# A change to a kernel

A Trainium2 kernel in Tile. Each change is traced through the code before it is run; then its result is given, and at the end why.

## The reference

~~~python
import numpy as np
import jax
import jax.numpy as jnp
def _softmax(x, axis=-1):
    return jax.nn.softmax(x, axis=axis)
def _gelu(x):
    return jax.nn.gelu(x, approximate=True)
def _silu(x):
    return jax.nn.silu(x)
def _sigmoid(x):
    return jax.nn.sigmoid(x)
def _layernorm(x, axis=-1, eps=1e-05):
    m = jnp.mean(x, axis=axis, keepdims=True)
    v = jnp.var(x, axis=axis, keepdims=True)
    return (x - m) / jnp.sqrt(v + eps)
def _scatter_add(tgt, idx, src, axis=0):
    return tgt.at[idx].add(src)
def _segment_sum(src, seg, n):
    return jax.ops.segment_sum(src, seg, n)
kernel_name = 'mk_cond_resid_d2_seqx_r4_6b2098'
def setup_inputs(seed: int=0):
    np.random.seed(seed)
    _w = jnp.asarray
    def _rec_inputs():
        import jax
        import jax.numpy as jnp
        _rk = jax.random.key(seed)
        x = -0.0003929 + 0.9999 * jax.random.normal(jax.random.fold_in(_rk, 1), (128, 64, 256), jnp.float32)
        _lenS = 64 - jax.random.randint(jax.random.fold_in(_rk, 7), (128,), 0, max(1, 64 // 4) + 1, jnp.int32)
        _lenS2 = 64 - jax.random.randint(jax.random.fold_in(_rk, 8), (128,), 0, max(1, 64 // 4) + 1, jnp.int32)
        itok_B_0_2 = jax.random.randint(jax.random.fold_in(_rk, 11), (128,), 0, 3, jnp.int32)
        condB_zX = jax.random.uniform(jax.random.fold_in(_rk, 12), (128,), jnp.float32, 0.0, 0.983423)
        condB_zY = jax.random.uniform(jax.random.fold_in(_rk, 13), (128,), jnp.float32, 0.0, 0.979075)
        condB_zR = jax.random.uniform(jax.random.fold_in(_rk, 14), (128,), jnp.float32, 0.0, 0.9968)
        return (x, itok_B_0_2, condB_zX, condB_zY, condB_zR)
    x, itok_B_0_2, condB_zX, condB_zY, condB_zR = _rec_inputs()
    def _L0_cond_setup():
        import jax, jax.numpy as jnp
        import numpy as np
        B, S, D, F, E = (8, 512, 256, 1024, 5)
        def _dense(x, wi_, wo_):
            return jax.nn.relu(x @ wi_) @ wo_
        key = jax.random.key(seed)
        ks = jax.random.split(key, 9)
        sc = 0.02
        return {'hidden_states': jax.random.normal(ks[0], (B, S, D), jnp.float32), 'type_label': jax.random.randint(ks[1], (B,), 0, E, jnp.int32), 'wi': jax.random.normal(ks[2], (E, D, F), jnp.float32) * sc, 'wo': jax.random.normal(ks[3], (E, F, D), jnp.float32) * sc, 'swi': jax.random.normal(ks[4], (2, D, F), jnp.float32) * sc, 'swo': jax.random.normal(ks[5], (2, F, D), jnp.float32) * sc, 'g1': jax.random.normal(ks[6], (3 * D, D), jnp.float32) * sc, 'g2': jax.random.normal(ks[7], (D, 3), jnp.float32) * sc}
    _L0_cond_all = _L0_cond_setup()
    _L0_cond_in = {k: v for k, v in _L0_cond_all.items() if k in ('wi', 'wo', 'swi', 'swo', 'g1', 'g2')}
    del _L0_cond_all
    def _L1_cond_setup():
        import jax, jax.numpy as jnp
        import numpy as np
        key = jax.random.key(seed)
        k1, k2, k3, k4 = jax.random.split(key, 4)
        B, H, W = (64, 256, 256)
        return {'y': jax.random.uniform(k1, (B, H, W), dtype=jnp.float32), 'zX': jax.random.uniform(k2, (B, 1), dtype=jnp.float32), 'zY': jax.random.uniform(k3, (B, 1), dtype=jnp.float32), 'zR': jax.random.uniform(k4, (B, 1), dtype=jnp.float32), 'dx': 1, 'dy': 1}
    _L1_cond_all = _L1_cond_setup()
    _L1_cond_in = {k: v for k, v in _L1_cond_all.items() if k in ()}
    del _L1_cond_all
    return {'x': x, 'itok_B_0_2': itok_B_0_2, 'condB_zX': condB_zX, 'condB_zY': condB_zY, 'condB_zR': condB_zR, 'L0_cond_wi': _L0_cond_in['wi'], 'L0_cond_wo': _L0_cond_in['wo'], 'L0_cond_swi': _L0_cond_in['swi'], 'L0_cond_swo': _L0_cond_in['swo'], 'L0_cond_g1': _L0_cond_in['g1'], 'L0_cond_g2': _L0_cond_in['g2']}
def reference(x, itok_B_0_2, condB_zX, condB_zY, condB_zR, L0_cond_wi, L0_cond_wo, L0_cond_swi, L0_cond_swo, L0_cond_g1, L0_cond_g2):
    import jax
    import jax.numpy as jnp
    def _L0_cond_ref(hidden_states, type_label, wi, wo, swi, swo, g1, g2):
        import jax, jax.numpy as jnp
        import numpy as np
        B, S, D, F, E = (8, 512, 256, 1024, 5)
        def _dense(x, wi_, wo_):
            return jax.nn.relu(x @ wi_) @ wo_
        x = hidden_states
        s0 = _dense(x, swi[0], swo[0])
        s1 = _dense(x, swi[1], swo[1])
        wi_sel = wi[type_label]
        wo_sel = wo[type_label]
        h = jax.nn.relu(jnp.einsum('bsd,bdf->bsf', x, wi_sel))
        eo = jnp.einsum('bsf,bfd->bsd', h, wo_sel)
        gate_in = jnp.concatenate([eo[:, 0], s0[:, 0], s1[:, 0]], axis=-1)
        w = jax.nn.softmax(jax.nn.relu(gate_in @ g1) @ g2, axis=-1)
        w = w[:, :, None, None]
        return eo * w[:, 0] + s0 * w[:, 1] + s1 * w[:, 2]
    def _L1_cond_ref(y, zX, zY, zR, dx, dy):
        import jax, jax.numpy as jnp
        import numpy as np
        yp_x = jnp.pad(y, ((0, 0), (0, 0), (1, 1)), mode='reflect')
        lap_x = (yp_x[:, :, :-2] - 2.0 * y + yp_x[:, :, 2:]) / (dx * dx)
        yp_y = jnp.pad(y, ((0, 0), (1, 1), (0, 0)), mode='reflect')
        lap_y = (yp_y[:, :-2, :] - 2.0 * y + yp_y[:, 2:, :]) / (dy * dy)
        du_dt = zX[:, :, None] * lap_x + zY[:, :, None] * lap_y + zR[:, :, None] * y * (1.0 - y)
        return du_dt
    x = x + _L0_cond_ref(x, itok_B_0_2, L0_cond_wi, L0_cond_wo, L0_cond_swi, L0_cond_swo, L0_cond_g1, L0_cond_g2)
    x = x + _L1_cond_ref(x, condB_zX[:, None], condB_zY[:, None], condB_zR[:, None], 1, 1)
    return x
_drawn_inputs = setup_inputs
def setup_inputs(seed=0):
    import zlib
    import numpy as np
    out = dict(_drawn_inputs(seed))
    spreads = {}
    factors = {'L0_cond_g1': 8.0, 'L0_cond_g2': 8.0}
    for name, (base, spread) in spreads.items():
        noise = np.random.default_rng([zlib.crc32(name.encode()), seed]).standard_normal(out[name].shape)
        drawn = base * np.exp(spread * noise) if base else spread * noise
        out[name] = jnp.asarray(drawn.astype(out[name].dtype))
    for name, factor in factors.items():
        out[name] = (out[name] * factor).astype(out[name].dtype)
    return out
~~~

## The kernel

This version passes the check below. Parts that the changes do not touch are left out, as marked.

~~~python
from contextlib import ExitStack
import concourse.bass as bass
import concourse.tile as tile
from concourse import mybir
from concourse._compat import with_exitstack
from concourse.masks import make_identity
F32 = mybir.dt.float32
F32R = mybir.dt.float32r
I32 = mybir.dt.int32
AF = mybir.ActivationFunctionType
ALU = mybir.AluOpType
AX = mybir.AxisListType
SP = mybir.EngineType.SP
P = 128
B, S, D, F = 128, 64, 256, 1024
NE = 5
NF = F // P
NQ = NF // 2
NB = 4
NU = B // NB + NE * (NB - 1) // NB
NSLOT = NU * NB
NQUAD = (B // NB - 3 * NE + 3) // 4
NPAIR = (B // NB - NE + 2) // 2
NBIG = NPAIR - 2 * NQUAD
NSURE = B // NB + 1 - 2 * NPAIR
HALF = NBIG - 1
UH = 2 * NPAIR + NSURE - 1
GROUPS = [(2 * NB * g, 2 * NB) for g in range(2 * NQUAD, NPAIR)] + [(u * NB, NB) for u in range(2 * NPAIR, UH)]
GROUPS.insert(HALF, (UH * NB, NB // 2))
NRUN = len(GROUPS)
GROUPS += [(u * NB, NB) for u in range(UH, NU)]
NG = len(GROUPS)
ST = 4
NT = S // ST
NP = NT // 2
N = ST * B
LAG = 2
EI = 100
NWARM = 8
# ... lines 40 to 42 left out
def cond_resid_kernel(ctx: ExitStack, tc: tile.TileContext, xg, xs, xn, itok, z, we, ws, g1, g2, out):
    nc = tc.nc
    const = ctx.enter_context(tc.tile_pool(name="const", bufs=1))
    wpool = ctx.enter_context(tc.tile_pool(name="wpool", bufs=8))
    win = ctx.enter_context(tc.tile_pool(name="win", bufs=2))
    pool4 = ctx.enter_context(tc.tile_pool(name="pool4", bufs=25))
    small = ctx.enter_context(tc.tile_pool(name="small", bufs=16))
    opool = ctx.enter_context(tc.tile_pool(name="opool", bufs=4))
    ppool = ctx.enter_context(tc.tile_pool(name="ppool", bufs=6, space=bass.MemoryType.PSUM))
    pseed = ctx.enter_context(tc.tile_pool(name="pseed", bufs=2, space=bass.MemoryType.PSUM))
    dram = ctx.enter_context(tc.tile_pool(name="dram", bufs=1, space=bass.MemoryType.DRAM))
    eo_d = dram.tile([NSLOT * NT, ST * D], F32, name="eo_d")
    sh_d = dram.tile([4, P, ST * D], F32, name="sh_d")
    wo_d = [dram.tile([P, 2 * 2 * D], F32, name=f"wo_d{i}") for i in range(2 * NQ)]
    wi_d = [dram.tile([P, 2, 7, P], F32, name=f"wi_d{i}") for i in range(2 * NQ)]
    def psum(name):
        return ppool.tile([P, 512], F32, tag="ps", name=name)
    def seeded(name):
        return pseed.tile([P, 512], F32, tag="pb", name=name)
    def slot4(name, dtype=F32R):
        return pool4.tile([P, 2, 512], dtype, tag="t4", name=name)
    def slot2(name, dtype=F32):
        return small.tile([P, 512], dtype, tag="s2", name=name)
    def mm(out_ap, lhsT, rhs, start, stop):
        tc.keep_in_program_order(
            nc.tensor.matmul(out_ap, lhsT=lhsT, rhs=rhs, start=start, stop=stop, skip_group_check=True)
        )
    class Ordered:
        on = False
        def __init__(self, engine):
            self.engine = engine
        def __getattr__(self, name):
            call = getattr(self.engine, name)
            def keep(*args, **kwargs):
                ins = call(*args, **kwargs)
                return tc.keep_in_program_order(ins) if Ordered.on else ins
            return keep
    vec, act, gps = (Ordered(engine) for engine in (nc.vector, nc.scalar, nc.gpsimd))
    def in_order(on):
        Ordered.on = on
    def dma(dst, src):
        tc.keep_in_program_order(nc.sync.dma_start(dst, src))
    def split(dst_hi, dst_lo, src, lo_eng):
        act.activation(dst_hi, src, AF.Copy)
        lo_eng.tensor_tensor(dst_lo, src, dst_hi.bitcast(F32), ALU.subtract)
    wsr, wop, wip = {}, {}, {}
    def load_ws(u, c0=0, c1=512):
        if u not in wsr:
            wsr[u] = slot4(f"wsr{u}", F32)
        e, q = divmod(u, NQ)
        dma(wsr[u][:, :, c0:c1], ws[e, :, 2 * q : 2 * q + 2, c0:c1])
    def slotw(name, shape, dtype):
        return wpool.tile(shape, dtype, tag="wo", name=name)
    def load_raw(u, src):
        wsr[u] = slotw(f"wsr{u}", [P, 2, 512], F32)
        dma(wsr[u], src)
    def split_wo(u):
        wop[u] = slotw(f"wo{u}", [P, 2, 2, D], F32R)
        split(wop[u][:, :, 0, :], wop[u][:, :, 1, :], wsr[u][:, :, 256:512], vec)
    def flat_wo(u):
        return wop[u].rearrange("p a b c -> p (a b c)").bitcast(F32)
    def keep_wo(u):
        dma(wo_d[u], flat_wo(u))
    def load_wo(u):
        wop[u] = slotw(f"wo{u}", [P, 2, 2, D], F32R)
        dma(flat_wo(u), wo_d[u])
    wsum = {}
    def sum_wi(u, eng):
        r = wsr[u]
        s = wsum[u] = slot2(f"wsum{u}")
        s1, s2, s3, s4 = (s[:, i * P : (i + 1) * P] for i in range(4))
        a11, a12, a21, a22 = (r[:, i, j * P : (j + 1) * P] for i in range(2) for j in range(2))
        eng.tensor_tensor(s1, a21, a22, ALU.add)
        eng.tensor_tensor(s2, s1, a11, ALU.subtract)
        eng.tensor_tensor(s3, a11, a21, ALU.subtract)
        eng.tensor_tensor(s4, a12, s2, ALU.subtract)
    def split_wi(u, parts=(0, 1)):
        r = wsr[u]
        if 0 in parts:
            wip[u] = win.tile([P, 2, 7, P], F32R, tag="w", name=f"wi{u}")
        w, a22 = wip[u], r[:, 1, P : 2 * P]
        blocks = ((A11, A22, r[:, 0, 0:256]), (A22, S1, a22)), ((S1, S4 + 1, wsum[u]),)
        for part in parts:
            for b0, b1, src in blocks[part]:
                dst = w[:, :, b0:b1, :].rearrange("p h b c -> p h (b c)")
                split(dst[:, 0, :], dst[:, 1, :], src, vec)
    def keep_wi(u):
        dma(wi_d[u], wip[u].bitcast(F32))
    def load_wi(n, q):
        u = (n % 2) * NQ + q
        w = win.tile([P, 2, 7, P], F32R, tag="w", name=f"wi{n}_{q}")
        dma(w.bitcast(F32), wi_d[u])
        wip[n * NQ + q] = w
    xraw, xop, xsum = {}, {}, {}
    def load_x(p, order=((0, 0), (1, 0), (0, 1), (1, 1))):
        for k, l in order:
            xraw[p, k, l] = slot2(f"xr{p}_{k}{l}")
            dma(xraw[p, k, l], xs[2 * p + l, :, k, :])
    def by_batch(ap):
        return ap.rearrange("p (j s) -> p j s", s=S)
    def sum_x(p, i, eng):
        b11, b12, b21, b22 = (xraw[p, k, l] for k in range(2) for l in range(2))
        like = by_batch if p >= EI else (lambda ap: ap)
        x = xsum[p, i] = slot2(f"xt{p}_{i}")
        a, b = {
            T1: lambda: (b12, b11),
            T2: lambda: (b22, like(xsum[p, T1])),
            T3: lambda: (b22, b12),
            T4: lambda: (b21, like(xsum[p, T2])),
        }[i]()
        eng.tensor_tensor(like(x), a, b, ALU.subtract)
    def split_x(p, i, eng):
        src = {B11: (0, 0), B21: (1, 0), B22: (1, 1)}
        src = xraw[(p,) + src[i]] if i in src else xsum[p, i]
        x = xop[p, i] = slot4(f"x{p}_{i}")
        like = by_batch if p >= EI and i in (B11, B21, B22) else (lambda ap: ap)
        split(like(x[:, 0, :]), like(x[:, 1, :]), src, eng)
    def behind(first, dst, load):
        gps.tensor_copy(dst[..., 0:1], first[..., 0:1])
        load()
    def load_ws_behind(first, u, c0, c1):
        if u not in wsr:
            wsr[u] = slot4(f"wsr{u}", F32)
        behind(first, wsr[u][:, 0, c0:c1], lambda: load_ws(u, c0, c1))
# ... lines 167 to 179 left out
    idle = small.tile([P, 512], mybir.dt.bfloat16, tag="s2", name="idle")
# ... lines 181 to 185 left out
    it_i = const.tile([P, 1], I32, name="it_i")
    nc.gpsimd.dma_start(it_i, itok)
    zt = const.tile([P, 3], F32, name="zt")
    g1t = opool.tile([P, ST + 2, D], F32, tag="yb", name="g1t")
    g2t = const.tile([P, 2, 3], F32, name="g2t")
    ident = const.tile([P, P], F32, name="ident")
    tab = const.tile([1, NSLOT + NU + 1], I32, name="tab")
    gidx = const.tile([P, NT], I32, name="gidx")
    gone = const.tile([P, 1], I32, name="gone")
    def order_batches():
        make_identity(nc, ident)
        tri = const.tile([P, P], F32, name="tri")
# ... lines 198 to 201 left out
        ones = const.tile([P, P], F32, name="ones")
        gps.memset(ones, 1.0)
        tables = slot2("below"), slot2("part")
        below, part = (t[:, 0 : 16 * NE * NE].rearrange("p (a b) -> p a b", b=4 * NE) for t in tables)
# ... lines 206 to 210 left out
        io_i = const.tile([P, NSLOT], I32, name="io_i")
        gps.iota(io_i, pattern=[[1, NSLOT]], base=0, channel_multiplier=0)
        io = const.tile([P, NSLOT], F32, name="io")
        vec.tensor_copy(io, io_i)
        bc_i = const.tile([P, 1], I32, name="bc_i")
        gps.iota(bc_i, pattern=[[0, 1]], base=0, channel_multiplier=1)
        bc = const.tile([P, 1], F32, name="bc")
        vec.tensor_copy(bc, bc_i)
        it = const.tile([P, 1], F32, name="it")
        vec.tensor_copy(it, it_i)
        vec.tensor_scalar(it, it, 0.0, float(NE - 1), ALU.max, ALU.min)
        oh = const.tile([P, NE], F32, name="oh")
# ... lines 223 to 227 left out
        rank = const.tile([P, NE], F32, name="rank")
        vec.tensor_copy(rank, pm[:, 0:NE])
        cnt = const.tile([P, NE], I32, name="cnt")
        vec.tensor_scalar(cnt, pm[:, NE : 2 * NE], float(NB - 1), None, ALU.add)
        cntb = const.tile([P, NE], I32, name="cntb")
        vec.tensor_scalar(cntb, cnt, -NB, None, ALU.bitwise_and)
        size = const.tile([P, 4, NE], F32, name="size")
        upto = const.tile([P, 4, NE], F32, name="upto")
# ... lines 236 to 248 left out
        base = const.tile([P, 4 * NE + 1], F32, name="base")
        vec.memset(base[:, 0:1], 0.0)
        vec.tensor_reduce(base[:, 1:], part, AX.X, ALU.add)
        shift = const.tile([P, 4, NE], F32, name="shift")
# ... lines 253 to 257 left out
        inside = const.tile([P, 3, NE], F32, name="inside")
# ... lines 259 to 263 left out
        slot = const.tile([P, 1], F32, name="slot")
        vec.tensor_reduce(slot, rank, AX.X, ALU.add)
        gf = const.tile([P, NT], F32, name="gf")
        slot16 = const.tile([P, 1], F32, name="slot16")
# ... lines 268 to 271 left out
        own = const.tile([P, NSLOT], F32, name="own")
# ... lines 273 to 276 left out
        ge = [const.tile([1, NU], F32, name=f"ge{i}") for i in range(4)]
        gt = const.tile([1, NU], F32, name="gt")
# ... lines 279 to 298 left out
    def clear_spare():
        zero = pool4.tile([P, ST * D], F32, tag="t4", name="zero")
        gps.memset(zero, 0.0)
        r0, r1 = UH * NB * NT, NSLOT * NT
        for r in range(r0, r1, P):
            n = min(P, r1 - r)
            dma(eo_d[r : r + n, :], zero[:n, :])
    graw, gw, gxr, gx, gval = {}, {}, {}, {}, {}
    spare = {}
    def own(g, key, make):
        if g < NRUN:
            return make()
        if key not in spare:
            spare[key] = make()
        return spare[key]
    def group_tile(g, shape, dtype, name):
        pool, tag = (pool4, "t4") if GROUPS[g][1] > NB else (small, "s2")
        return own(g, name, lambda: pool.tile(shape, dtype, tag=tag, name=f"{name}{g}"))
    def load_batches(s0, n, dst):
        for j0 in range(0, n, NB):
            _, vals = nc.values_load_multi_w_load_instructions(
                tab[0:1, s0 + j0 : s0 + j0 + NB], engines=(SP,), min_val=0, max_val=B - 1,
                skip_runtime_bounds_check_because="the table's entries are bounded on the chip",
            )
            for j in range(min(NB, n)):
                dma(dst(j0 + j), xg[bass.ds(vals[j], 1), :, :].rearrange("o p k -> p (o k)"))
    def load_group_x(g):
        s0, n = GROUPS[g]
        xr = gxr[g] = group_tile(g, [P, n, 2 * S], F32, "gxr")
        load_batches(s0, n, lambda j: xr[:, j, :])
    def expert_of(slot):
        u = slot // NB
        return nc.values_load(
            tab[0:1, NSLOT + u : NSLOT + u + 1], engines=(SP,), min_val=0, max_val=NE - 1,
            skip_runtime_bounds_check_because="the table's entries are bounded on the chip",
        )
    def group_expert(g):
        gval[g] = expert_of(GROUPS[g][0])
    def load_fours(n):
        s0 = (n - EI) * 4 * NB
        gval[n] = expert_of(s0)
        if n == EI:
            load_we(n, 0)
        xr = [opool.tile([P, ST + 2, D], F32, tag="yb", name=f"xr{n}_{l}") for l in range(2)]
        xr = [t.rearrange("p r d -> p (r d)")[:, 0 : 4 * S * NB].rearrange("p (j c) -> p j c", c=2 * S) for t in xr]
        load_batches(s0, 4 * NB, lambda j: xr[j // (2 * NB)][:, j % (2 * NB), :])
        for k in range(2):
            for l in range(2):
                xraw[n, k, l] = xr[l][:, :, k * S : (k + 1) * S]
    def load_we(n, q):
        load_raw(n * NQ + q, we[bass.ds(gval[n], 1), :, 2 * q : 2 * q + 2, :].rearrange("o p f c -> p (o f) c"))
    def load_group_w(g):
        group_expert(g)
        for h in range(NQ):
            r = own(g, ("raw", h), lambda: slot4(f"gwr{g}_{h}", F32))
            dma(r, we[bass.ds(gval[g], 1), :, 2 * h : 2 * h + 2, :].rearrange("o p f c -> p (o f) c"))
            graw[g, 2 * h], graw[g, 2 * h + 1] = r[:, 0, :], r[:, 1, :]
    def load_group(g):
        load_group_w(g)
        load_group_x(g)
    def load_first_group():
        load_group_x(0)
        group_expert(0)
        for f in range(NF):
            graw[0, f] = slot2(f"gwr0_{f}")
            dma(graw[0, f], we[bass.ds(gval[0], 1), :, f, :].rearrange("o p c -> p (o c)"))
    def split_group_x(g):
        hi = group_tile(g, [P, 2, GROUPS[g][1], S], F32R, "gxh")
        lo = group_tile(g, [P, 2, GROUPS[g][1], S], F32R, "gxl")
        src = gxr.pop(g).rearrange("p j (k s) -> p k j s", k=2)
        act.activation(hi, src, AF.Copy)
        gps.tensor_tensor(lo, src, hi.bitcast(F32), ALU.subtract)
        gx[g] = (hi.rearrange("p k j s -> p k (j s)"), lo.rearrange("p k j s -> p k (j s)"))
    def split_group_w(g, f):
        w = own(g, ("w", f), lambda: slot4(f"gw{g}_{f}"))
        split(w[:, 0, :], w[:, 1, :], graw[g, f], vec)
        gw[g, f] = w
    eot, yb, sh = {}, {}, {}
    wgt = const.tile([P, 3], F32, name="wgt")
    cz = const.tile([P, 3], F32, name="cz")
    gate_in = {}
    def gather(dst, src, idx):
        nc.gpsimd.indirect_dma_start(
            out=dst, out_offset=None, in_=src, in_offset=bass.IndirectOffsetOnAxis(ap=idx, axis=0)
        )
    def load_eo(t):
        eot[t] = pool4.tile([P, ST * D], F32, tag="t4", name=f"eo{t}")
        gather(eot[t], eo_d[:, :], gidx[:, t : t + 1])
    def load_y(t):
        yb[t] = opool.tile([P, ST + 2, D], F32, tag="yb", name=f"yb{t}")
        dma(yb[t][:, 2:, :], xn[:, t * ST : (t + 1) * ST, :])
    def load_gate():
        eog = small.tile([P, D], F32, tag="s2", name="eog")
        gather(eog, eo_d.rearrange("r (s d) -> (r s) d", d=D)[:, :], gone)
        gate_in["eo"] = eog
    def load_sh(t):
        for j in range(2):
            sh[t, j] = pool4.tile([P, ST, D], F32, tag="t4", name=f"sh{t}_{j}")
            dma(sh[t, j].rearrange("p s d -> p (s d)"), sh_d[2 * t + j])
    def load_row():
        row = gate_in["row"] = small.tile([P, 2, D], F32, tag="s2", name="row")
        for j in range(2):
            dma(row[:, j, :], sh_d[j, :, 0:D])
    def gate_shared():
        g = gate_in["s"] = small.tile([P, 4, P], F32, tag="s2", name="gis")
        pt = psum("pt_s")
        for i in range(4):
            tc.keep_in_program_order(
                nc.tensor.transpose(
                    pt[:, i * P : (i + 1) * P], gate_in["row"][:, i // 2, (i % 2) * P : (i % 2 + 1) * P], ident
                )
            )
        vec.tensor_copy(g.rearrange("p i c -> p (i c)"), pt)
    def gate_expert():
        g = gate_in["e"] = small.tile([P, 2, P], F32, tag="s2", name="gie")
        pt = psum("pt_e")
        for i in range(2):
            tc.keep_in_program_order(
                nc.tensor.transpose(pt[:, i * P : (i + 1) * P], gate_in["eo"][:, i * P : (i + 1) * P], ident)
            )
        vec.tensor_copy(g.rearrange("p i c -> p (i c)"), pt[:, 0 : 2 * P])
    def gate_hidden(src, blocks, name):
        ph = psum(name)
        for m in range(2):
            for i, block in enumerate(blocks):
                rhs = gate_in[src][:, i, :]
                mm(ph[:, m * P : (m + 1) * P], g1t[:, block, m * P : (m + 1) * P], rhs, i == 0, i == len(blocks) - 1)
        return ph[:, 0 : 2 * P]
    def gate_hidden_s():
        gate_in["hs"] = small.tile([P, 2 * P], F32, tag="s2", name="ghs")
        vec.tensor_copy(gate_in["hs"], gate_hidden("s", range(2, 6), "pgs"))
    def gate_hidden_e():
        gh = gate_in["h"] = small.tile([P, 2, P], F32, tag="s2", name="gh")
        flat = gh.rearrange("p m c -> p (m c)")
        vec.tensor_tensor(flat, gate_hidden("e", range(2), "pge"), gate_in["hs"], ALU.add)
        vec.tensor_scalar(flat, flat, 0.0, None, ALU.max)
    def gate_weights():
# ... lines 436 to 438 left out
        nmx = const.tile([P, 1], F32, name="nmx")
        lg = const.tile([P, 3], F32, name="lg")
# ... lines 441 to 444 left out
        sm = const.tile([P, 1], F32, name="sm")
# ... lines 446 to 448 left out
    def step_factors():
        vec.tensor_add(cz[:, 0:1], zt[:, 0:1], zt[:, 1:2])
        vec.tensor_scalar(cz[:, 0:1], cz[:, 0:1], -2.0, 1.0, ALU.mult, ALU.add)
        vec.tensor_add(cz[:, 0:1], cz[:, 0:1], zt[:, 2:3])
        vec.tensor_scalar(cz[:, 1:2], zt[:, 2:3], -1.0, None, ALU.mult)
        vec.tensor_scalar(cz[:, 2:3], zt[:, 1:2], 2.0, None, ALU.mult)
    def add_y(t, src, j, rows):
        y = yb[t][:, 2 + rows[0] : 2 + rows[-1] + 1, :]
        vec.scalar_tensor_tensor(y, src, wgt[:, j : j + 1], y, ALU.mult, ALU.add)
    def start_y(t, half):
        e = eot[t].rearrange("p (s d) -> p s d", d=D)
        add_y(t, e[:, 2 * half : 2 * half + 2, :], 0, (2 * half, 2 * half + 1))
    def halo(t):
        if t == 0:
            act.activation(yb[0][:, 1:2, :], yb[0][:, 3:4, :], AF.Copy)
        else:
            act.activation(yb[t][:, 0:2, :], yb[t - 1][:, ST : ST + 2, :], AF.Copy)
    dif = {}
    def half_rows(t, half):
        if t == 0:
            return (2, 2) if half == 0 else (4, 1)
        if t == NT - 1:
            return (1, 2) if half == 0 else (3, 1)
        return (1 + 2 * half, 2)
    def edges(dst, c, eng):
        if eng is act:
            act.activation(dst[..., 0 : D : D - 1], c[..., 1 : D - 1 : D - 3], AF.Copy, scale=2.0)
        else:
            eng.tensor_scalar(dst[..., 0 : D : D - 1], c[..., 1 : D - 1 : D - 3], 2.0, None, ALU.mult)
    def diffuse_a(t, half, eng=gps, edge=gps):
        y = yb[t]
        r0, n = half_rows(t, half)
        c = y[:, r0 : r0 + n, :]
        a, b, q = (small.tile([P, 2, D], F32, tag="s2", name=f"l{k}{t}_{r0}") for k in "abq")
        dif[t, half] = a[:, :n, :], b[:, :n, :], q[:, :n, :], c
        act.activation(q[:, :n, :], c, AF.Identity, bias=cz[:, 0:1], scale=cz[:, 1:2])
        eng.tensor_tensor(a[:, :n, 1 : D - 1], c[:, :, 0 : D - 2], c[:, :, 2:D], ALU.add)
        edges(a[:, :n, :], c, edge)
        eng.tensor_tensor(b[:, :n, :], y[:, r0 - 1 : r0 - 1 + n, :], y[:, r0 + 1 : r0 + 1 + n, :], ALU.add)
    def diffuse_b(t, half, step):
        a, b, q, c = dif[t, half]
        if step == 0:
            vec.tensor_mul(q, q, c)
        elif step == 1:
            vec.scalar_tensor_tensor(q, a, zt[:, 0:1], q, ALU.mult, ALU.add)
        else:
            vec.scalar_tensor_tensor(q, b, zt[:, 1:2], q, ALU.mult, ALU.add)
            diffuse_end(t, half)
    def diffuse_end(t, half):
        a, b, q, c = dif.pop((t, half))
        r0, n = half_rows(t, half)
        s0 = ST * t + r0 - 2
        dma(out[:, s0 : s0 + n, :], q)
    ha, hb, accs, late = {}, {}, {}, []
    def tokens(n):
        return n if n >= EI else n // 2
    def product(dst, w, i, x, start, stop):
        for j, (wp, xp) in enumerate(((0, 0), (0, 1), (1, 0))):
            mm(dst, w[:, wp, i, :], x[:, xp, :], start and j == 0, stop and j == 2)
    def hidden(store, key, src):
        h = slot4(f"h{key[0]}_{key[1]}{'ab'[store is hb]}")
        act.activation(h[:, 0, :], src, AF.Relu)
        vec.scalar_tensor_tensor(h[:, 1, :], src, 0.0, h[:, 0, :].bitcast(F32), ALU.max, ALU.subtract)
        store[key] = h
    def run(work):
        for w in work:
            w()
    def finish_late():
        run(late)
        late.clear()
    def unit(n, q, gaps, hooks):
# ... lines 520 to 522 left out
        pa = psum(f"pa{n}_{q}")
        pb = seeded(f"pb{n}_{q}")
        product(pa, w, A11, xop[p, B11], True, False)
        act.activation(pb, pa, AF.Copy)
        finish_late()
        run(gaps[0])
        run(hooks[0])
        product(pb, w, S2, xop[p, T2], False, False)
        product(pa, w, A12, xop[p, B21], False, True)
        u2 = slot2(f"u2_{n}_{q}")
        act.activation(u2, pb, AF.Copy)
        hidden(ha, (n, f), pa)
        run(gaps[1])
        run(hooks[1])
        product(pb, w, S3, xop[p, T3], False, False)
        pd = psum(f"pd{n}_{q}")
        product(pd, w, S1, xop[p, T1], True, False)
        u3 = slot2(f"u3_{n}_{q}")
        act.activation(u3, pb, AF.Copy)
        c22 = slot2(f"c22_{n}_{q}")
        vec.tensor_tensor(c22, pd, u3, ALU.add)
        run(gaps[2])
        run(hooks[2])
        product(pb, w, A22, xop[p, T4], False, True)
        product(pd, w, S4, xop[p, B22], False, True)
        hidden(hb, (n, f + 1), c22)
        hidden(ha, (n, f + 1), pb)
        vec.tensor_tensor(pd, pd, u2, ALU.add)
        late.append(lambda: hidden(hb, (n, f), pd))
        run(hooks[3])
    def plain_weights(u, raw):
        w = slot4(f"wi_plain{u}").rearrange("p h c -> p (h c)").rearrange("p (h f c) -> p h f c", h=2, f=2)
        split(w[:, 0, :, :], w[:, 1, :, :], raw[:, :, 0:256], vec)
        return w
    def plain_tile(n, q, l, w, x, bank, apart=False):
        ps = [bank(f"pu{n}_{q}{l}{f}") for f in range(2)]
        todo = [(k, j, wp, xp) for k in range(2) for j, (wp, xp) in enumerate(((0, 0), (0, 1), (1, 0)))]
        order = [(f, *t) for f in range(2) for t in todo] if apart else [(f, *t) for t in todo for f in range(2)]
        for f, k, j, wp, xp in order:
            mm(ps[f], w[:, wp, f, k * P : (k + 1) * P], x[k][:, xp, :], k + j == 0, k == 1 and j == 2)
        return [lambda f=f: hidden((ha, hb)[l], (n, 2 * q + f), ps[f]) for f in range(2)]
    def plain_units():
        x12 = slot4("x12")
        w = []
        def weights(u):
            w.append(plain_weights(u, wsr[u]))
        def tile(u, l, bank=psum):
            return plain_tile(0, u, l, w[u], (xop[0, B11], xop[0, B21]) if l == 0 else (x12, xop[0, B22]), bank)
        split_x(0, B11, vec)
        weights(0)
# ... lines 573 to 582 left out
        sum_wi(2, gps)
        wide, narrow = tile_a(0, 0)
        run(tile(1, 0))
        run(wide)
# ... lines 587 to 597 left out
    def row_work(n, l, i, fs, wide):
        store = (ha, hb)[l]
        u0 = n * NQ if n >= EI else n % 2 * NQ
        def one(f):
            key = n, l, i
            if key not in accs:
                accs[key] = ppool.tile([P, 2, D], F32, tag="ps", name=f"acc{n}_{l}{i}")
# ... lines 605 to 611 left out
            else:
                mm(accs[key][:, 0, :], h[:, 1, cols], wo[:, 0, :], False, f == NF - 1)
                if f == NF - 1:
                    evacuate(n, l, i)
        return [lambda f=f: one(f) for f in fs]
    def tile_a(n, q):
        fs = (2 * q, 2 * q + 1)
        if n == 2 * NP - 1:
            return [[w for f in fs for i in range(ST) for w in row_work(n, 0, i, (f,), wide)] for wide in (True, False)]
        return [[w for i in range(ST) for w in row_work(n, 0, i, fs, wide)] for wide in (True, False)]
    def tile_b(n, rows, fs=range(NF)):
        return [[w for i in rows for w in row_work(n, 1, i, fs, wide)] for wide in (True, False)]
    def evacuate(n, l, i):
        acc = accs.pop((n, l, i))
        if n >= EI:
            o = small.tile([P, D], F32, tag="s2", name=f"eo{n}_{l}{i}")
            act.activation(o, acc[:, 0, :], AF.Copy)
            vec.tensor_add(o, acc[:, 1, :], o)
            r0 = ((n - EI) * 4 * NB + l * 2 * NB) * S + i * P
            dma(eo_d.rearrange("r (s d) -> (r s) d", d=D)[r0 : r0 + P, :], o)
        elif n < 2:
            if i == 0:
                sh[l, n] = pool4.tile([P, ST, D], F32, tag="t4", name=f"sh{l}_{n}")
# ... lines 635 to 637 left out
            if i == ST - 1:
                dma(sh_d[2 * l + n], sh.pop((l, n)).rearrange("p s d -> p (s d)"))
        else:
            t = n // 2 * 2 + l
            for half in (0,) if n == 2 * NP - 1 else (1, 0):
                add_y(t, acc[:, half, :], 1 + n % 2, (i, i))
    def item(n, before, bg):
        last, first = n == 2 * NP - 1, n == 0
        for q in range(NQ):
            hooks = [bg.get((q, j), []) for j in range(4)]
            if first and q < 2:
                gaps = None
            elif q == 0:
                wide, narrow = before
                gaps = [wide[: len(wide) // 2], wide[len(wide) // 2 :], narrow]
            else:
                wide, narrow = tile_a(n, q - 1)
                gaps = [wide[:5], wide[5:], narrow]
            if first and q == 0:
                plain_units()
            elif last and q == NQ - 1:
                end_unit(n, gaps, hooks)
            elif not first or q > 1:
                unit(n, q, gaps, hooks)
        if last:
            return None
        wide, narrow = tile_a(n, NQ - 1)
        run(row_work(n, 1, 0, range(NF - 2), True))
        finish_late()
        run(wide)
        run(narrow)
        run(bg.get((NQ, 0), []))
        rest = row_work(n, 1, 0, (NF - 2, NF - 1), True)
        w1, _ = tile_b(n, (1,))
        run(rest + w1 + tile_b(n, (0, 1))[1])
        run(bg.get((NQ, 1), []))
        return tile_b(n, (2, 3))
    last_raw, last_op = {}, {}
    def load_last(n):
        q, p = NQ - 1, n // 2
        last_raw["w"] = slot4("w_last", F32)
        dma(last_raw["w"][:, :, 0:256], ws[n % 2, :, 2 * q : 2 * q + 2, 0:256])
        last_raw["x"] = slot2("x_last")
        dma(last_raw["x"], xs[2 * p + 1, :, 0, :])
    def split_last_w(n):
        last_op["w"] = plain_weights("_last", last_raw["w"])
    def split_last_x(n):
        x = last_op["x"] = slot4("x12_last")
        split(x[:, 0, :], x[:, 1, :], last_raw["x"], vec)
    def diagonals():
        d = slot2("diag")
        last_op["d"] = [d[:, i * P : (i + 1) * P] for i in range(3)]
        for dst, f in zip(last_op["d"], (zt[:, 0:1], zt[:, 1:2], cz[:, 2:3])):
            act.activation(dst, ident, AF.Copy, scale=f)
    def end_unit(n, gaps, hooks):
# ... lines 693 to 696 left out
        run(out_a)
        for g in gaps:
            run(g)
        for h in hooks:
            run(h)
        for i in range(ST):
            for wide in (True, False):
                run(row_work(n, 0, i, (2 * q, 2 * q + 1), wide))
        diffuse_a(t - 1, 0, vec, act)
        out_b = plain_tile(n, q, 1, w, (last_op["x"], xop[p, B22]), psum, True)
# ... lines 707 to 726 left out
        qb, qc = (small.tile([P, D], F32, tag="s2", name=f"end_q{k}") for k in "bc")
        lb, lc = (psum(f"lin_{k}")[:, 0:D] for k in "bc")
        def beside(dst, row, stop=False):
            mm(dst[:, 1:D], dx, row[:, 0 : D - 1], False, False)
            mm(dst[:, 0 : D - 1], dx, row[:, 1:D], False, False)
            mm(dst[:, 0 : D : D - 1], dx, row[:, 1 : D - 1 : D - 3], False, stop)
# ... lines 733 to 746 left out
        diffuse_b(t, 1, 2)
        vec.tensor_tensor(qc, lc, qc, ALU.add)
        nc.scalar.dma_start(out[:, S - 1, :], qc)
        vec.tensor_tensor(qb, lb, qb, ALU.add)
        nc.sync.dma_start(out[:, S - 2, :], qb)
    hbuf, gacc, total = {}, {}, []
    def up(g, f):
        w, (xh, xl), cols = gw[g, f], gx[g], GROUPS[g][1] * S
        ps = own(g, ("up", f % 2), lambda: (seeded if f % 2 and cols == 512 else psum)(f"up{g}_{f}"))
        todo = [(k, wp, xx) for k in range(2) for wp, xx in ((0, xh), (0, xl), (1, xh))]
        for i, (k, wp, xx) in enumerate(todo):
            mm(ps[:, :cols], w[:, wp, k * P : (k + 1) * P], xx[:, k, :], i == 0, i == len(todo) - 1)
        hi = own(g, ("h", f), lambda: slot2(f"gh{g}_{f}", F32R))
        lo = slot2(f"gl{g}_{f}", F32R) if cols == 512 else hi[:, 256:512]
        act.activation(hi[:, :cols], ps[:, :cols], AF.Relu)
        vec.scalar_tensor_tensor(
            lo[:, :cols], ps[:, :cols], 0.0, hi[:, :cols].bitcast(F32), ALU.max, ALU.subtract
        )
        hbuf[g, f] = hi, lo
    def down(g, fs):
        w = [gw.pop((g, f)) for f in fs]
        m = GROUPS[g][1] * S // P
        h = [hbuf.pop((g, f)) for f in fs]
        if fs[0] == 0:
            gacc[g] = [
                own(g, ("acc", i), lambda: ppool.tile([P, 2, D], F32, tag="ps", name=f"gacc{g}_{i}")) for i in range(m)
            ]
        for i in range(m):
            for j, f in enumerate(fs):
                mm(gacc[g][i], h[j][0][:, i * P : (i + 1) * P], w[j][:, :, 256:512], f == 0, False)
        for i in range(m):
            for j, f in enumerate(fs):
                mm(gacc[g][i][:, 0, :], h[j][1][:, i * P : (i + 1) * P], w[j][:, 0, 256:512], False, f == NF - 1)
            if fs[-1] == NF - 1 and g != NRUN - 1:
                store_group(g, i)
    def store_group(g, i):
        acc = gacc[g][i]
        o = own(g, ("o", i), lambda: small.tile([P, D], F32, tag="s2", name=f"ge{g}_{i}"))
        act.activation(o, acc[:, 0, :], AF.Copy)
        vec.tensor_add(o, acc[:, 1, :], o)
        r0 = GROUPS[g][0] * S + i * P
        dma(eo_d.rearrange("r (s d) -> (r s) d", d=D)[r0 : r0 + P, :], o)
    def ahead(g, f):
        if g >= NRUN:
            return
        if f == 0:
            if g == NRUN - 3:
                slots = nc.values_load(
                    tab[0:1, NSLOT + NU : NSLOT + NU + 1], min_val=0, max_val=NSLOT,
                    skip_runtime_bounds_check_because="the table's entries are bounded on the chip",
                )
                total.append(slots)
            if g + 1 < NRUN:
                if g <= NBIG and g != HALF:
                    load_group_w(g + 1)
                if g != HALF:
                    load_group_x(g + 1)
            if g < 2:
                reload(g)
            for u in range(3 * g, min(3 * g + 3, 2 * NQ)):
                load_wo(u)
            if g == NRUN - 2:
                load_x(1)
            if g == NRUN - 1:
                load_wi(2, 0)
                load_wi(2, 1)
                load_row()
        if f == 5 and g < 2:
            again(g)
        if g + 1 == HALF and f == 4:
            load_group_x(g + 2)
        if f == 6 and (g + 1 == HALF or NBIG <= g < NRUN - 2):
            load_group_w(g + 2)
        if g == 0 and f + FIRST < NF:
            split_group_w(0, f + FIRST)
        if g == HALF + 1 and f + 6 < NF:
            split_group_w(g, f + 6)
        if g + 1 < NRUN:
            if f == (0 if g == HALF else 4):
                split_group_x(g + 1)
            if g != HALF or f < 6:
                split_group_w(g + 1, f)
        elif f < 7:
            if f < 4:
                sum_x(1, T1 + f, gps)
            split_x(1, (B11, B21, T2, T3, T1, T4, B22)[f], vec)
    def stream(g0, g1):
        steps = [(g, tuple(range(f, f + LAG))) for g in range(g0, g1) for f in range(0, NF, LAG)]
        for i in range(len(steps) + 1):
            if i < len(steps):
                for f in steps[i][1]:
                    ahead(steps[i][0], f)
                    up(steps[i][0], f)
            if i >= 1:
                down(*steps[i - 1])
    def join(*parts):
        bg = {}
        for part in parts:
            for k, v in part.items():
                bg.setdefault(k, []).extend(v)
        return bg
    def at(k, *work):
        return {divmod(k, 4): list(work)}
    FIRST = 4
    def out_parts(u):
        split_wo(u)
        if u < 2 * NQ:
            keep_wo(u)
    def in_parts(u, parts):
        split_wi(u, parts)
        if 1 in parts and u < 2 * NQ:
            keep_wi(u)
    UNITS = list(range(2 * NQ)) + list(range(EI * NQ, (EI + NQUAD) * NQ))
    def load_unit(u):
        if u in wsr:
            return
        if u < 2 * NQ:
            load_ws(u)
        else:
            load_we(*divmod(u, NQ))
    def weights_of(n, first=0):
        parts = []
        for q in range(first, NQ):
            v = UNITS.index(n * NQ + q)
            own, *behind = UNITS[v : v + 4]
            if len(behind) > 0:
                parts.append(at(4 * q, lambda u=behind[0]: in_parts(u, (0,))))
                parts.append(at(4 * q + 1, lambda u=behind[0]: in_parts(u, (1,))))
            parts.append(at(4 * q + 2, lambda u=own: out_parts(u)))
            if len(behind) > 1:
                parts.append(at(4 * q + 3, lambda u=behind[1]: sum_wi(u, vec)))
            if len(behind) > 2:
                parts.append(at(4 * q + 3, lambda u=behind[2]: load_unit(u)))
        return join(*parts)
    def reload(u):
        e, q = divmod(u, NQ)
        load_raw(u, ws[e, :, 2 * q : 2 * q + 2, :])
    def again(u):
        sum_wi(u, gps)
        split_wi(u)
        keep_wi(u)
        wip.pop(u)
    ordering = order_batches()
    def order():
        next(ordering, None)
    bg = join(
        at(8, lambda: split_x(0, T1, vec), lambda: split_x(0, T4, vec), lambda: sum_wi(3, vec), lambda: load_ws(4)),
        weights_of(0, 2),
        at(14, order),
        at(16, order),
        at(17, order),
    )
    left = item(0, ([], []), bg)
    def next_fours(n, sums, splits):
        return join(
            *(at(k, lambda i=i: sum_x(n, i, vec)) for i, k in zip((T1, T2, T3, T4), sums)),
            *(
                at(k, lambda i=i: split_x(n, i, gps if i == B22 else vec))
                for i, k in zip((B11, T2, B21, T3, T1, T4, B22), splits)
            ),
        )
    bg = join(
        weights_of(1),
        at(2, order),
        at(3, lambda: load_fours(EI)),
        at(8, lambda: dma(zt, z)),
        at(11, clear_spare, lambda: dma(g1t, g1), lambda: dma(g2t, g2)),
        next_fours(EI, (10, 12, 14, 15), (15, 16, 16, 16, 16, 17, 17)),
    )
    left = item(1, left, bg)
    for n in range(EI, EI + NQUAD):
        parts = [weights_of(n)]
        if n + 1 < EI + NQUAD:
            parts += [
                at(0, lambda: load_fours(n + 1)),
                next_fours(n + 1, (6, 10, 14, 15), (15, 16, 16, 16, 16, 17, 17)),
            ]
        else:
            parts += [
                at(12, load_first_group),
                at(16, lambda: split_group_x(0), *(lambda f=f: split_group_w(0, f) for f in range(FIRST))),
            ]
        left = item(n, left, join(*parts))
    wide, narrow = left
    run(wide + narrow)
    in_order(False)
    stream(0, NRUN)
    tc.mark_branch_hint_location("seldom", "LikelyTaken", (mybir.EngineType.PE,))
    with tc.If(total[0] > UH * NB, label="seldom"):
        for g in range(NRUN, NG):
            load_group(g)
            split_group_x(g)
            for f in range(NF):
                split_group_w(g, f)
            stream(g, g + 1)
    in_order(True)
    for i in range(len(gacc[NRUN - 1])):
        store_group(NRUN - 1, i)
    def ahead_w(n):
        return {
            (q, 3): [lambda m=n + (q + 2) // NQ, r=(q + 2) % NQ: load_wi(m, r)]
            for q in range(NQ)
            if n * NQ + q + 2 < 2 * NP * NQ - 1
        }
    def next_x(p):
        if p == NP:
            return {}
        if p == 2:
            sums, splits, eng, slow = (8, 9, 10, 11), (12, 15, 14, 16, 16, 17, 16), gps, (B11, B21, B22)
        else:
            sums, splits, eng, slow = (10, 12, 14, 15), (15, 16, 16, 16, 16, 17, 17), vec, (B22,)
        return join(
            at(4, lambda: load_x(p)),
            *(at(k, lambda i=i: sum_x(p, i, eng)) for i, k in zip((T1, T2, T3, T4), sums)),
            *(
                at(k, lambda i=i: split_x(p, i, gps if i in slow else vec))
                for i, k in zip((B11, T2, B21, T3, T1, T4, B22), splits)
            ),
        )
    def diffusion(t, k, with_halo=True, second=3, steps=(0, 1, 2)):
        parts = [at(k, lambda: halo(t))] if with_halo else []
        for half in range(2):
            i = k + second * half
            parts.append(at(i, lambda half=half: diffuse_a(t, half)))
            for step in range(3):
                parts.append(at(i + 2 + steps[step] * half + step * (1 - half), lambda half=half, step=step: diffuse_b(t, half, step)))
        return join(*parts)
    def starts(t, k, apart=1):
        return join(*(at(k + apart * half, lambda half=half: start_y(t, half)) for half in range(2)))
    def sums(t, k):
        work = []
        for j in range(2):
            for half in range(2):
                rows = 2 * half, 2 * half + 1
                work.append(
                    lambda j=j, rows=rows: add_y(t, sh[t, j][:, rows[0] : rows[1] + 1, :], 1 + j, rows)
                )
        work += [lambda half=half: start_y(t, half) for half in range(2)]
        return join(*(at(k + i, w) for i, w in enumerate(work)))
    left = [], []
    for p in range(1, NP):
        ta, tb = 2 * p, 2 * p + 1
        for e in range(2):
            n = 2 * p + e
            parts = [ahead_w(n)]
            if n == 2:
                load_gate()
                parts.append(at(0, gate_shared))
                parts.append(at(1, gate_hidden_s))
                parts.append(at(4, lambda: load_y(0)))
                parts.append(at(5, step_factors))
                parts.append(at(4, gate_expert))
                parts.append(at(6, gate_hidden_e, lambda: load_y(2)))
                parts.append(at(7, lambda: load_sh(0)))
# ... lines 1001 to 1040 left out
def kernel(x, itok_B_0_2, condB_zX, condB_zY, condB_zR, L0_cond_wi, L0_cond_wo, L0_cond_swi, L0_cond_swo, L0_cond_g1, L0_cond_g2):
# ... lines 1042 to 1045 left out
    def weights(wi, wo):
        wi, wo = np.asarray(wi), np.asarray(wo)
        e = wi.shape[0]
        a = wi.reshape(e, 2, P, NF, P).transpose(0, 2, 3, 1, 4).reshape(e, P, NF, 2 * P)
        b = wo.reshape(e, NF, P, D).transpose(0, 2, 1, 3)
        return np.ascontiguousarray(np.concatenate([a, b], axis=-1))
# ... lines 1052 to 1063 left out
    args = [
        nc.dram_tensor(f"{n}_in", a.shape, mybir.dt.from_np(a.dtype), kind="ExternalInput").ap()
        for n, a in arrays.items()
    ]
    args.append(nc.dram_tensor("y_out", (B, S, D), F32, kind="ExternalOutput").ap())
# ... lines 1069 to 1073 left out
~~~

## The check

Each version is built for the chip and then run in the instruction-level simulator with its race detector on. The run must end, and the outputs must be finite and agree with the reference within bounds. A version can fail by a data race, a semaphore race, a deadlock, NaN or inf, wrong values, a read of memory that it has not written, or a refusal by the build. The simulator fills memory that was never written with NaN and refuses most reads of bytes that still belong to an earlier tile. Tile gives a tile its slot at its first write; tiles of one tag take their slots in the order in which the code first writes them, while other ready work may be reordered; a deadlock over slots is found when the kernel is built.

## Change 1, to the kernel above

~~~diff
--- before.py
+++ after.py
@@ -546,8 +546,12 @@
         product(pb, w, A22, xop[p, T4], False, True)
         product(pd, w, S4, xop[p, B22], False, True)
         hidden(hb, (n, f + 1), c22)
-        hidden(ha, (n, f + 1), pb)
-        vec.tensor_tensor(pd, pd, u2, ALU.add)
+        soon = n < 2 or n >= EI
+        for is_sum in (soon, not soon):
+            if is_sum:
+                vec.tensor_tensor(pd, pd, u2, ALU.add)
+            else:
+                hidden(ha, (n, f + 1), pb)
         late.append(lambda: hidden(hb, (n, f), pd))
         run(hooks[3])
     def plain_weights(u, raw):
@@ -774,11 +778,15 @@
         for i in range(m):
             for j, f in enumerate(fs):
                 mm(gacc[g][i], h[j][0][:, i * P : (i + 1) * P], w[j][:, :, 256:512], f == 0, False)
-        for i in range(m):
+        def narrow(i):
             for j, f in enumerate(fs):
                 mm(gacc[g][i][:, 0, :], h[j][1][:, i * P : (i + 1) * P], w[j][:, 0, 256:512], False, f == NF - 1)
-            if fs[-1] == NF - 1 and g != NRUN - 1:
+            if fs[-1] == NF - 1:
                 store_group(g, i)
+        if (g, fs[-1]) == (NRUN - 1, NF - 1):
+            return [lambda i=i: narrow(i) for i in range(m)]
+        for i in range(m):
+            narrow(i)
     def store_group(g, i):
         acc = gacc[g][i]
         o = own(g, ("o", i), lambda: small.tile([P, D], F32, tag="s2", name=f"ge{g}_{i}"))
@@ -819,12 +827,12 @@
             load_group_w(g + 2)
         if g == 0 and f + FIRST < NF:
             split_group_w(0, f + FIRST)
-        if g == HALF + 1 and f + 6 < NF:
-            split_group_w(g, f + 6)
+        if g == HALF + 1 and f + 4 < NF:
+            split_group_w(g, f + 4)
         if g + 1 < NRUN:
             if f == (0 if g == HALF else 4):
                 split_group_x(g + 1)
-            if g != HALF or f < 6:
+            if g != HALF or f < 4:
                 split_group_w(g + 1, f)
         elif f < 7:
             if f < 4:
@@ -834,11 +842,13 @@
         steps = [(g, tuple(range(f, f + LAG))) for g in range(g0, g1) for f in range(0, NF, LAG)]
         for i in range(len(steps) + 1):
             if i < len(steps):
+                in_order(steps[i][0] == HALF)
                 for f in steps[i][1]:
                     ahead(steps[i][0], f)
                     up(steps[i][0], f)
             if i >= 1:
-                down(*steps[i - 1])
+                rest = down(*steps[i - 1])
+        return rest
     def join(*parts):
         bg = {}
         for part in parts:
@@ -911,7 +921,7 @@
         at(3, lambda: load_fours(EI)),
         at(8, lambda: dma(zt, z)),
         at(11, clear_spare, lambda: dma(g1t, g1), lambda: dma(g2t, g2)),
-        next_fours(EI, (10, 12, 14, 15), (15, 16, 16, 16, 16, 17, 17)),
+        next_fours(EI, (10, 12, 14, 16), (16, 16, 16, 16, 16, 17, 17)),
     )
     left = item(1, left, bg)
     for n in range(EI, EI + NQUAD):
@@ -919,7 +929,7 @@
         if n + 1 < EI + NQUAD:
             parts += [
                 at(0, lambda: load_fours(n + 1)),
-                next_fours(n + 1, (6, 10, 14, 15), (15, 16, 16, 16, 16, 17, 17)),
+                next_fours(n + 1, (6, 10, 14, 16), (16, 16, 16, 16, 16, 17, 17)),
             ]
         else:
             parts += [
@@ -930,7 +940,7 @@
     wide, narrow = left
     run(wide + narrow)
     in_order(False)
-    stream(0, NRUN)
+    rest = stream(0, NRUN)
     tc.mark_branch_hint_location("seldom", "LikelyTaken", (mybir.EngineType.PE,))
     with tc.If(total[0] > UH * NB, label="seldom"):
         for g in range(NRUN, NG):
@@ -940,8 +950,6 @@
                 split_group_w(g, f)
             stream(g, g + 1)
     in_order(True)
-    for i in range(len(gacc[NRUN - 1])):
-        store_group(NRUN - 1, i)
     def ahead_w(n):
         return {
             (q, 3): [lambda m=n + (q + 2) // NQ, r=(q + 2) % NQ: load_wi(m, r)]
@@ -983,7 +991,7 @@
                 )
         work += [lambda half=half: start_y(t, half) for half in range(2)]
         return join(*(at(k + i, w) for i, w in enumerate(work)))
-    left = [], []
+    left = rest, []
     for p in range(1, NP):
         ta, tb = 2 * p, 2 * p + 1
         for e in range(2):
~~~

### Trace

**Step 1. The hunks.**
- H1, `unit`: for n < 2 or n ≥ EI, `pd += u2` (VectorE, PSUM tag "ps") moves ahead of `hidden(ha, (n, f + 1), pb)` (tag "pb", new "t4" tile).
- H2, `down`: for (NRUN−1, last fs) the lo-part matmuls and `store_group` are returned as closures. This touches `gacc` ("ps"), `hi`, `gw` ("t4"), `o` ("s2") and `eo_d`.
- H3, `ahead`: the weight splits of group HALF+1 are divided 4/4 instead of 6/2 ("t4").
- H4, `stream`: `in_order` is on for steps of group HALF; `rest` is returned.
- H5, H6, `next_fours`: the T4 sum moves from hook 15 to 16 and the B11 split from 15 to 16.
- H7, H8: `rest` is kept, and the stores after the `If` are removed.
- H9: `left = rest, []`, so the closures run in the gaps of item 2.

**Step 2. Constants.** NU = 32 + 15//4 = 35; NQUAD = (32−15+3)//4 = 5; NPAIR = 29//2 = 14; NBIG = 4; NSURE = 33−28 = 5; HALF = 3; UH = 32.
- GROUPS: g0–g2 start at slots 80, 88, 96 with n = 8. g3 = (128, 2). g4 = (104, 8). g5–g8 start at 112, 116, 120, 124 with n = 4.
- NRUN = 9. The spare groups are g9–g11, at 128, 132, 136.
- g8 has m = 4·64/128 = 2 and cols = 256, so `lo = hi[:, 256:512]`.

**Step 3. H1.** Does the swap break a dependency? The add touches `pd` and `u2`; `hidden` reads `pb` and writes `h`. The tiles are disjoint and `pb` and `pd` come from different pools. `pd` is complete after `product(pd, w, S4, ..., False, True)`, printed above both. The order of "t4" first writes is unchanged, since the add allocates nothing. For 2 ≤ n < EI the tuple is (False, True), the old order.

**Step 4. H3.** Is every `gw[4, f]` made before `up(4, f)`? During g3, `g != HALF or f < 4` splits f = 0..3. During g4, `ahead(4, f)` splits f+4 for f = 0..3, which gives 4..7. `up(4, 4)` comes after `ahead(4, 0)`. All eight are split once. The raw tiles `graw[4, *]` come from `load_group_w(g + 2)` at g = 2, f = 6, which is earlier. Splits 4 and 5 move later, so the "t4" count late in g3 drops. The raw tile `gwr4_2` lives two trips longer while two `gw` tiles appear later, so there is no net growth.

**Step 5. H4.** `rest` is assigned at every i ≥ 1. The last call in `stream(0, 9)` is `down(8, (6, 7))`, which returns two closures. In the `If`, `down` returns None and the value is unused. The flag is True at steps 12–15, False from step 16, and `in_order(True)` restores it after the `If`. The added edges follow program order, as do the data edges and the first-write order of each tag, so no cycle is formed among these edges; slot waits are not covered by this.

**Step 6. H5, H6.** Hook 16 is `divmod(16, 4)` = (4, 0) = `(NQ, 0)`, which `item` runs. `join` puts sums before splits, so `sum_x(T4)` precedes the splits there. T4 needs `xsum[T2]` from hook 12 and is split at hook 17. B11 writes key `xop[n + 1, B11]` (`xop[EI, B11]` for H5), first used in the next item. The order of "t4" first writes among the splits stays B11, T2, B21, T3, T1.

**Step 7. PSUM slots across the `If`.** "ps" has 6 slots.
- The `If` body holds `("up", 0)`, `("up", 1)` (both `psum`, since cols = 256) and two `("acc", i)`, which is 4 tiles.
- `gacc[8]` holds 2 across the block. The passing code holds the same two, because its stores follow the `If`. The total is 6, which fits.

**Step 8. The open accumulation across the `If`.** `gacc8_i` now stays open until a matmul with start False. Each PSUM tile has its own bank. The Trainium skill, "PSUM — Partial Sum Buffer", states that `first_mm` clears bits only in the bank of its output. The body's first matmuls hit the other four banks, so the bits of `gacc8_i` stay set and `narrow` accumulates correctly.

**Step 9. SBUF slots across the `If`.**
- "t4": `gw8_6` and `gw8_7` are newly held. The body needs 4 raw + 8 `w` = 12. Live from outside are the seven `xop[1, *]`, plus these 2, giving 21 of 25 by the printed lines.
- "s2" has 16 slots. The body's spare tiles are reused over g9–g11 and all live together: gxr, gxh, gxl, 8 `h` and 2 `o` make 13.
- Outside tiles on "s2": `row` (written at g8, f = 0, read by `gate_shared` afterwards), plus the new `gh8_6` and `gh8_7`. The `xraw[1]` and `xsum[1]` tiles have their last readers in g8's `ahead`.
- The total is 13 + 1 + 2 = 16 of 16, which fits exactly. `idle` is also on "s2", and its uses are in left-out lines.

**Step 10. PSUM slots in item 2.** Unit (2, 0) writes `pa`, then `gaps[0]` = `narrow(0)`, later `gaps[1]` = `narrow(1)`, then `pd`. With `gate_shared` and `gate_hidden_s` at hooks 0 and 1, the count is at most gacc ×2, `pa`, `pt_s`, `pgs`, `pd` = 6, and several are freed earlier. No slot wait is left unmet.

**Step 11. Who writes `eo_d` before its first read?** Group 8 writes the view `(r s) d` at `r0 = 124·64 + i·128`, which is rows 7936–8191, the data of slots 124–127.
- In the passing code both stores precede the loop over p.
- Now they run inside `item(2, ...)`, while `if n == 2: load_gate()` is called directly while `parts` is built, before that item is traced.
- `load_gate` issues `gather(eog, eo_d.rearrange(...)[:, :], gone)`, whose input pattern spans all of `eo_d`.
- In program order the gather therefore precedes both stores of group 8. The dependency becomes write-after-read, so the stores wait for the gather.
- `clear_spare` zeroes only from row `UH * NB * NT` = 2048 of `eo_d`, which is slot 128 upward. Slots 124–127 have no earlier writer.

**Step 12. Are those slots read?** There are 128 batches, and each expert is padded to a multiple of 4. With three labels the total is 128 to 136 slots, and the spare region starts at 128. Slots 124–127 are therefore in use, and at most three of a unit's four slots are padding. The slot assignment lies in the left-out part of `order_batches`, and so does the computation of `gone`. For a batch in these slots the gather fetches its position-0 row of unwritten DRAM into `eog`.

**Step 13. What follows.** Memory never written holds NaN. `eo_d` is a fresh DRAM tile in a pool with its own names, so the bytes belong to no earlier tile. The gather reads that NaN for `eog`, which feeds the gate path. No race arises, since the gather is ordered before the stores. The `load_eo` calls are in lines 1001–1040, left out; any that follow hook (0, 1) see the stored rows.

**Step 14. Weighing.** H1, H3, H4, H5 and H6 close. The "s2" count at the `If` is exactly at its limit, so a build deadlock is possible only if an unseen tile is live there. The early gather of step 11 is certain on every schedule. It reads rows nobody has written, which could be reported as an unwritten read, but the simulator's fill makes NaN in `eog` the likelier report. The forecast is failure by NaN in the gate path.

Verdict before the run: it produces NaN or inf (chance of passing: 5 in 100).

### Result

The version produced NaN or inf.

~~~text
NonfiniteError: eo_d_81 has 768 nan elements, 2.34375% of the runs that the gather moves
~~~

## Trying a fix

Step 11 found it: 768 NaN are 3 rows of 256, and 2.34375% makes the gather 128 × 256, `eog`'s shape. The direct `load_gate()` precedes H9's deferred stores. The gather must follow `narrow(1)`; hook 1 comes right behind it and before `gate_expert` at hook 4.

~~~diff
--- before.py
+++ after.py
@@ -999,5 +999,5 @@
             parts = [ahead_w(n)]
             if n == 2:
-                load_gate()
+                parts.append(at(1, load_gate))
                 parts.append(at(0, gate_shared))
                 parts.append(at(1, gate_hidden_s))
~~~

`gaps[0]` and `gaps[1]` run both stores before hook 1, so the gather gets a read-after-write wait on every row of group 8. `eog` takes its "s2" slot later, behind `gis` and `u2`; the tiles it may wait for are released by earlier work. The remaining risk is a `load_eo` in lines 1001 to 1040 that is traced before `narrow(1)`, or a slot count there. Chance of passing: 87 in 100.

The patched version passed the check.

The pass confirms that the gather behind both stores of group 8 reads finite rows and that `eog` still gets its slot. It cures the fault and keeps every hunk, the deferred stores included. The early start of the gather, from before item 2, is given up. No run tested a hunk alone, so none is proven by itself, and the patched version was not run on a chip.

## Why change 1 failed

The rule that decides comes from the code: `eo_d` is a DRAM tile whose rows hold no result of the kernel until `store_group`, `evacuate` or `clear_spare` writes them, so a gather over it has to be traced after the stores of all rows that it may fetch. Before the change, the loop `store_group(NRUN - 1, i)` right after the `If` kept that order. A chip would gather whatever bytes those rows of HBM held, so the gate weights of those batches could be wrong (not run).

The trace in hindsight. Step 11 decided it, and step 13 named the NaN. Step 6 slips in one detail: `xsum[T2]` comes from hook 12 only for `next_fours(EI, ...)`; for `next_fours(n + 1, ...)` it comes from hook 10, which is still before the T4 sum.

Step 12 rested on left-out lines for the slot assignment and `gone`; the three NaN rows fit batches in slots 124–127, though the message names no slot. Step 9 left `idle` open, and step 10 counted from printed lines only. The failing version reached the simulator, so the build found no slot deadlock in it, and the patched version passed the whole check. Nothing behind the gather was seen, because the check stopped at the gather.

To carry over. When stores to a tile are deferred into closures that run later, list every read of that tile, gathers included, and check that each is traced after the last store it needs. A direct call made while a hook list is being built is traced before the item that runs those closures.
